# A change to a kernel

A Trainium2 kernel in Tile. Each change is traced through the code before it is run; then its result is given, and at the end why.

## The inputs

From the reference program:

~~~python
kernel_name = 'mk_gnn_resnorm_d1_gnn_r8_36cd62'
_drawn_inputs = setup_inputs
def setup_inputs(seed: int=0):
    np.random.seed(seed)
    _w = jnp.asarray
    def _rec_inputs():
        import jax
        import jax.numpy as jnp
        _gk = jax.random.key(seed)
        x = -0.000202 + 1 * jax.random.normal(jax.random.fold_in(_gk, 1), (12500, 128), jnp.float32)
        _s = jax.random.randint(jax.random.fold_in(_gk, 2), (100000,), 0, 12500, jnp.int32)
        _d = jax.random.randint(jax.random.fold_in(_gk, 3), (100000,), 0, 12500, jnp.int32)
        _loop = jnp.arange(12500, dtype=jnp.int32)
        src = jnp.concatenate([_s, _d, _loop])
        dst = jnp.concatenate([_d, _s, _loop])
        _o = jnp.argsort(dst, stable=True)
        src = src[_o]
        dst = dst[_o]
        edge_attr_128 = -4.21973e-05 + 0.999841 * jax.random.normal(jax.random.fold_in(_gk, 11), (212500, 128), jnp.float32)
        return (x, src, dst, edge_attr_128)
    x, src, dst, edge_attr_128 = _rec_inputs()
    def _L0_gnn_setup():
        import jax, jax.numpy as jnp
        import numpy as np
        NUM_HEADS = 8
        BN_EPS = 1e-05
        ATTN_EPS = 1e-06
        key = jax.random.key(seed)
        N, E, D = (6250, 75000, 128)
        ks = jax.random.split(key, 7)
        s = 1.0 / np.sqrt(D).astype(np.float32)
        return {'x': jax.random.normal(ks[0], (N, D), jnp.float32), 'edge_attr': jax.random.normal(ks[1], (E, D), jnp.float32), 'WQ': jax.random.normal(ks[2], (D, D), jnp.float32) * s, 'WK': jax.random.normal(ks[3], (D, D), jnp.float32) * s, 'WV': jax.random.normal(ks[4], (D, D), jnp.float32) * s, 'WE': jax.random.normal(ks[5], (D, D), jnp.float32) * s, 'bn_gamma': jnp.ones((D,), jnp.float32), 'bn_beta': jnp.zeros((D,), jnp.float32), 'edge_index': jax.random.randint(ks[6], (2, E), 0, N, dtype=jnp.int32)}
    _L0_gnn_all = _L0_gnn_setup()
    _L0_gnn_in = {k: v for k, v in _L0_gnn_all.items() if k in ('WQ', 'WK', 'WV', 'WE', 'bn_gamma', 'bn_beta')}
    del _L0_gnn_all
    return {'x': x, 'src': src, 'dst': dst, 'edge_attr_128': edge_attr_128, 'L0_gnn_WQ': _L0_gnn_in['WQ'], 'L0_gnn_WK': _L0_gnn_in['WK'], 'L0_gnn_WV': _L0_gnn_in['WV'], 'L0_gnn_WE': _L0_gnn_in['WE'], 'L0_gnn_bn_gamma': _L0_gnn_in['bn_gamma'], 'L0_gnn_bn_beta': _L0_gnn_in['bn_beta']}
def setup_inputs(seed=0):
    import zlib
    import numpy as np
    out = dict(_drawn_inputs(seed))
    spreads = {'L0_gnn_bn_gamma': (1.0, 0.2), 'L0_gnn_bn_beta': (0.0, 0.1)}
    factors = {}
    for name, (base, spread) in spreads.items():
        noise = np.random.default_rng([zlib.crc32(name.encode()), seed]).standard_normal(out[name].shape)
        drawn = base * np.exp(spread * noise) if base else spread * noise
        out[name] = jnp.asarray(drawn.astype(out[name].dtype))
    for name, factor in factors.items():
        out[name] = (out[name] * factor).astype(out[name].dtype)
    return out
~~~

## The kernel

This version passes the check below. Parts that the changes do not touch are left out, as marked.

~~~python
from contextlib import ExitStack
import concourse.bass as bass
import concourse.tile as tile
from concourse import mybir
from concourse.bass import ds
from concourse._compat import with_exitstack
F32 = mybir.dt.float32
BF16 = mybir.dt.bfloat16
U8 = mybir.dt.uint8
I32 = mybir.dt.int32
AF = mybir.ActivationFunctionType
OP = mybir.AluOpType
AX = mybir.AxisListType
ET = mybir.EngineType
P = 128
H = 8
DH = 16
W = P + H
G = 8
U = 4
WN = 64
CH = 512
NSLOT = 8
NX = 8
EARLY = 3
RUN = 64
ROWS = P
FIRST_ROW = 8
LATE = 8
ROW_LAG = 2
SP_ROWS = 8
WORDS = 4
RQ = 4
NSEM = 6
LAST = [3, 2]
def plan(N, T):
# ... lines 37 to 43 left out
    for j, c in enumerate(cuts[1:]):
        need = (c + (64 if c < N - CH else 24)) * T
        g = next((g for g, t in enumerate(starts) if t * N >= need), None)
        if g is not None:
# ... lines 48 to 50 left out
def row_plan(sizes):
    full, n = sizes.count(U) // 2, SP_ROWS
    groups, end = [], P
    while FIRST_ROW + -(-end // n) - 1 + ROW_LAG < full:
        groups.append(max(NX, FIRST_ROW + -(-end // n) - 1 + ROW_LAG))
        end += P
    assert sorted(set(groups)) == groups
    return groups
def row_groups(sizes):
    return [2 * g for g in row_plan(sizes)]
# ... lines 61 to 76 left out
    beta: bass.AP,
    thr: bass.AP,
    out: bass.AP,
    slow_only: bool = False,
):
    nc = tc.nc
    N, D = out.shape
    T = src.shape[1]
    NW = dstb.shape[1]
    usizes, ustarts, cuts, due, _ = plan(N, T)
    NG = NW // 2
    sizes = [usizes[2 * g] + usizes[2 * g + 1] for g in range(NG)]
    starts = [ustarts[2 * g] for g in range(NG)]
    NCH = len(cuts) - 1
    assert D == P and NW == len(usizes)
    ctx.enter_context(tc.manual_schedule())
    consts = ctx.enter_context(tc.tile_pool(name="consts", bufs=1))
    dram = ctx.enter_context(tc.tile_pool(name="dram", bufs=1, space=bass.MemoryType.DRAM))
    rows = ctx.enter_context(tc.tile_pool(name="rows", bufs=1))
    lps = ExitStack()
    pps = ExitStack()
    psp = pps.enter_context(tc.tile_pool(name="psum", bufs=1, space=bass.MemoryType.PSUM))
    wp = lps.enter_context(tc.tile_pool(name="work", bufs=2))
    tps = ExitStack()
    tab = tps.enter_context(tc.tile_pool(name="table", bufs=1))
    late = []
    kvd = dram.tile([N, 2 * P], F32, name="kvd")
    relT = dram.tile([T, P], BF16, name="relT")
    small_ps = psp.tile([P, 4, P], F32, name="ps_m", bufs=1)
    sum_ps = psp.tile([P, 4 * P], F32, name="ps_a", bufs=1)
    iota_ps, spare_ps = small_ps[:, 2, :], sum_ps[:, W:W + P]
    def exp_ps(g):
        c = (g % 2) * G * H
        return small_ps[:, 3, c:c + G * H].rearrange("p (t h) -> p t h", h=H)
    nxg = min(NX, sum(k == G for k in sizes))
    srcs = consts.tile([P, T], I32, name="srcs")
    nc.scalar.dma_start(srcs[:, :nxg * G], src[:, :nxg * G])
    w_kv = consts.tile([P, 2 * P], F32, name="w_kv")
    nc.sync.dma_start(w_kv[:, :P], wk)
    nc.sync.dma_start(w_kv[:, P:], wv)
    hx = consts.tile([P, N + P], F32, name="hx")
    cut = RUN * U
    loaded = [0]
    def load_xT(upto):
        while loaded[0] < min(upto, N):
            c = loaded[0]
            n = min(512 if c < 1024 else 1024, N - c)
            nc.sync.dma_start(hx[:, c:c + n], xT[:, c:c + n])
            loaded[0] += n
    load_xT(1024)
    base_i = consts.tile([P, NW], I32, name="base_i")
    rel_i = consts.tile([P, T], I32, name="rel_i")
    rel = rel_i.bitcast(F32)
    w_q = consts.tile([P, P], F32, name="w_q")
    w_e = consts.tile([P, P], F32, name="w_e")
    gb = consts.tile([P, 2], F32, name="gb")
    def load_rest():
        nc.scalar.dma_start(base_i, bass.AP(tensor=dstb.tensor, offset=dstb.offset, ap=[[0, P], [1, NW]]))
        nc.scalar.dma_start(rel_i[:, :cut], dst[:, :cut])
        nc.scalar.dma_start(w_q, wq)
        nc.scalar.dma_start(w_e, we)
        nc.scalar.dma_start(srcs[:, nxg * G:cut], src[:, nxg * G:cut])
    def load_last():
        load_row_ids()
        nc.scalar.dma_start(rel_i[:, cut:], dst[:, cut:])
        nc.scalar.dma_start(srcs[:, cut:], src[:, cut:])
        nc.scalar.dma_start(gb[:, 0:1], gamma)
        nc.scalar.dma_start(gb[:, 1:2], beta)
    io_i = wp.tile([P, 4, P], I32, name="xt", bufs=2)[:, 0, :]
    nc.gpsimd.iota(io_i, pattern=[[1, P]], base=0, channel_multiplier=0)
    pi_i = consts.tile([P, 1], I32, name="pi_i")
    nc.gpsimd.iota(pi_i, pattern=[[0, 1]], base=0, channel_multiplier=1)
    nc.vector.tensor_copy(iota_ps, io_i)
    piota = consts.tile([P, 1], F32, name="piota")
    nc.vector.tensor_copy(piota, pi_i)
    ident = consts.tile([P, P], F32, name="ident")
    nc.vector.tensor_scalar(ident, iota_ps, piota, None, op0=OP.is_equal)
    wiota = consts.tile([P, 1], F32, name="wiota")
    nc.vector.tensor_copy(wiota[:WN], piota[:WN])
    nc.vector.tensor_scalar(wiota[WN:], piota[WN:], float(-WN), None, op0=OP.add)
    cent = consts.tile([P, P], F32, name="cent")
    nc.vector.tensor_scalar(cent, ident, -1.0 / P, None, op0=OP.add)
    ones = consts.tile([P, 1], F32, name="ones")
    nc.vector.memset(ones, 1.0)
    ones_row = consts.tile([1, P], F32, name="ones_row")
    nc.vector.memset(ones_row, 1.0)
    eps = consts.tile([P, 1], F32, name="eps")
    nc.vector.memset(eps, 1e-5)
    nc.vector.memset(hx[:, N:], 0.0)
    stats = consts.tile([P, NCH, 6], F32, name="stats")
    KV, XG, SLOT, PAIR = {}, {}, {}, {}
    free = list(range(NSLOT))
    pending = list(range(nxg, NG))
    table = [False]
    steady = [False]
    def slot(i):
        return rows.tile([P, 2 * G * P], F32, name=f"slot{i}")
    first = slot(NSLOT).rearrange("p (h c d) -> p h c d", h=2, d=2 * P)
    def table_tile(q):
        return first[:, q % 4] if q % 4 < 2 else tab.tile([P, 4, 2 * P], F32, name="t", bufs=2)
    def kv_view(g, t):
        SLOT[g] = t[0]
        v = t[1].rearrange("p (g d) -> p g d", d=2 * P)
        KV[g] = lambda a, b, c, n=P: (v[:, a:b, c:c + n] if g not in by_row or b < G else
                                      by_row[g][:, :, c:c + n])
    def gather(out, table, e):
        return nc.gpsimd.indirect_dma_start(out=out, out_offset=None, in_=table,
                                            in_offset=bass.IndirectOffsetOnAxis(ap=srcs[:, e:e + 1], axis=0))
    queued = []
    def issue(n=0):
        while len(queued) > n:
            f, *a = queued.pop(0)
            f(*a)
    def pace(step):
        if queued:
            f, *a = queued.pop(0)
            tc.add_manual_dep(f(*a).ins, step.ins.name,
                              mybir.DependencyInfo(mybir.DependencyClass.Sync, mybir.DependencyReason.DATA),
                              reason="pace")
# ... lines 196 to 210 left out
    rows_in = [tc.alloc_semaphore(f"rows_in{i}") for i in range(NSEM)]
    row_ids = consts.tile([P, blocks * cols], I32, name="row_ids")
    nc.vector.memset(row_ids, 0)
    kvb = kvd.bitcast(U8).rearrange("n d -> (n d)")
    def parts(g, a, b):
        return [(a, b - 1), (b - 1, b)] if g in by_row and b == G else [(a, b)]
    def load_row_ids():
        for p, c, m, w, at in row_loads:
            nc.scalar.dma_start(row_ids[p:p + m, c:c + w], bass.AP(
                tensor=rsrc.tensor, offset=rsrc.offset + at, ap=[[n, m], [1, w]]))
    def fetch_rows(g):
        if g not in fill:
            return
        q = fill[g]
        c = q // P * cols
        _, offs = nc.values_load_multi_w_load_instructions(
            row_ids[q % P:q % P + 1, c:c + cols], engines=(ET.SP,), min_val=0, max_val=(N - 1) * 8 * P,
            skip_runtime_bounds_check_because="node ids")
        for r, off in zip(range(q * n, min(q * n + n, tot)), offs):
            k = row_tiles[r // P]
            if r % P == 0:
                by_row[k] = rows.tile([P, 1, 2 * P], F32, name="byrow", bufs=2)
            d = nc.sync.dma_start(by_row[k][r % P:r % P + 1, 0, :].bitcast(U8), kvb[ds(off, 8 * P)].unsqueeze(0))
            d.then_inc(rows_in[r // P % NSEM], 16)
            tc.no_tile_sem_insts.add(d.ins.name)
            tc.add_to_no_dep_group(f"rows{k}", d.ins)
    def rows_there(g):
        k = row_tiles.index(g)
        w = nc.vector.wait_ge(rows_in[k % NSEM], 16 * P * (k // NSEM + 1))
        tc.declare_fence(w.ins, group=f"rows{g}")
    def own(g, a, b, step):
        if g in by_row and b == G and b - a == 1:
            tc.declare_no_dep(step.ins, group=f"rows{g}", reason="the semaphore of the rows")
    def load_kv():
        while free and pending and table[0]:
            g = pending.pop(0)
            i = free.pop(0)
            kv_view(g, (i, slot(i)))
            for j in range(sizes[g] - (g in by_row)):
                queued.append((gather, KV[g](j, j + 1, 0, 2 * P).rearrange("p a d -> p (a d)"), kvd,
                               starts[g] + j))
            if not steady[0]:
                issue()
# ... lines 254 to 264 left out
    def evac(o, i, act=None):
        turn[0] += 1
        if act or (act is None and turn[0] % 2):
            return nc.scalar.activation(o, i, AF.Copy)
        return nc.vector.tensor_copy(o, i)
    def wide():
        t = psp.tile([P, 4, P], F32, name=("ps_e", "ps_q")[turn[0] % 2], bufs=2)
        return t.rearrange("p (a b) d -> p a (b d)", b=2)
    def turned():
        return psp.tile([P, 4, P], F32, name="ps_t", bufs=2)
    XT = {}
    def turn_x(g, a, act=None):
        XT[g, a] = wp.tile([P, 4, P], F32, name="xt", bufs=2)
        ps = turned()
        for j in range(4):
            nc.tensor.transpose(ps[:, j, :], XG[g][:, a + j, :], ident)
        evac(XT[g, a], ps, act)
    def project(g, a, ps_kv, act=None):
        for c in (0, 2):
            ps = ps_kv()
            for j in (0, 1):
                nc.tensor.matmul(ps[:, j, :], XT[g, a][:, c + j, :], w_kv, start=True, stop=True)
            evac(KV[g](a + c, a + c + 2, 0, 2 * P), ps, act)
        if a and (g % 2 or g == nxg - 1):
            free.append(PAIR[g // 2])
            load_kv()
    def within(f, g):
        return f(g) if 0 <= g < NG else None
    runs = []
    for w, k in enumerate(usizes):
        if runs and runs[-1][2] == k and runs[-1][1] - runs[-1][0] < RUN:
            runs[-1][1] = w + 1
        else:
            runs.append([w, w + 1, k])
    def vw(a, r):
        return a[:, ustarts[r[0]]:ustarts[r[0]] + (r[1] - r[0]) * r[2]].rearrange("p (g k) -> p g k", k=r[2])
    def bc(a, r):
        return a[:, r[0]:r[1], None].to_broadcast([P, r[1] - r[0], r[2]])
    base_f = consts.tile([P, NW], F32, name="base_f")
    lim = consts.tile([P, NW], F32, name="lim")
    keep = consts.tile([P, NG], F32, name="keep")
    carry = consts.tile([P, NG], F32, name="carry")
    def locate():
        nc.vector.tensor_copy(base_f, base_i)
        nc.vector.tensor_sub(lim[:, :NW - 1], base_f[:, 1:], base_f[:, :NW - 1])
        nc.vector.memset(lim[:, NW - 1:], float(P))
        of = lim.rearrange("p (g h) -> p g h", h=2)
        for h in (0, 1):
            r = slice(h * WN, (h + 1) * WN)
            nc.vector.tensor_scalar(keep[r], of[r, :, h], wiota[r], None, op0=OP.is_gt)
            nc.vector.tensor_scalar(carry[r], of[r, :, h], wiota[r], None, op0=OP.is_equal)
        nc.vector.tensor_scalar(lim, lim, WN - 0.5, None, op0=OP.min)
    def place(r):
        nc.vector.tensor_copy(vw(rel, r), vw(rel_i, r))
        nc.vector.tensor_tensor(vw(rel, r), vw(rel, r), bc(base_f, r), op=OP.subtract)
        end = ustarts[r[0]] + (r[1] - r[0]) * r[2]
        for t in range(ustarts[r[0]], end, P):
            n = min(P, end - t)
            ps = spare_ps
            nc.tensor.transpose(ps[:n], rel[:, t:t + n], ident)
            row = wp.tile([P, P], BF16, name="relrow", bufs=2)
            nc.vector.tensor_copy(row[:n], ps[:n])
            nc.scalar.dma_start(relT[t:t + n, :], row[:n])
    RB = {}
    def load_quad(q):
        t = late[0].tile([P, RQ, U * P], BF16, name="rbq", bufs=2)
        for h in (0, 1):
            at = ustarts[2 * RQ * q + h] * P
            nc.sync.dma_start(t[h * WN:(h + 1) * WN], bass.AP(
                tensor=relT.tensor, offset=relT.offset + at, ap=[[0, WN], [G * P, RQ], [1, U * P]]))
        for k in range(RQ):
            RB[RQ * q + k] = t[:, k, :]
    quads = range(-(-2 * LATE // RQ), sizes.count(G) // RQ)
    def load_rel(g):
        if g // RQ in quads:
            return
        RB[g] = wp.tile([P, U * P], BF16, name="rb", bufs=3)
        for h in (0, 1):
            t, n = ustarts[2 * g + h], usizes[2 * g + h]
            nc.sync.dma_start(RB[g][h * WN:(h + 1) * WN, :n * P],
                              bass.AP(tensor=relT.tensor, offset=relT.offset + t * P, ap=[[0, WN], [1, n * P]]))
    mv = consts.tile([P, 2], F32, name="mv")
    ab = consts.tile([P, 2], F32, name="ab")
    flat = stats.rearrange("p c k -> p (c k)")
    NPRE = NCH - 3
    pre = consts.tile([P, 3], F32, name="pre")
    nc.vector.memset(pre[:, 0:1], 1.0)
    npre = consts.tile([P, 3], F32, name="npre")
    nc.vector.memset(npre, float(cuts[NPRE]))
    nc.vector.memset(npre[:, 1:2], 1.0)
    def norm_first():
        nc.vector.bn_aggr(pre[:, 1:3], stats[:, :NPRE, :])
        nc.vector.tensor_tensor(stats[:, NPRE - 1, 3:6], pre, npre, op=OP.mult)
    def norm_scale(at=0):
        nc.vector.bn_aggr(mv, flat[:, at:])
        nc.scalar.activation(ab[:, 0:1], mv[:, 1:2], AF.Sqrt, bias=eps)
        nc.vector.reciprocal(ab[:, 0:1], ab[:, 0:1])
        nc.vector.tensor_mul(ab[:, 0:1], ab[:, 0:1], gb[:, 0:1])
    def norm_shift():
        nc.vector.tensor_mul(ab[:, 1:2], ab[:, 0:1], mv[:, 0:1])
        nc.vector.tensor_sub(ab[:, 1:2], gb[:, 1:2], ab[:, 1:2])
    warm = consts.tile([P, 1], F32, name="warm")
    bad = consts.tile([P, len(runs) + 1], F32, name="bad")
    bad_i = consts.tile([1, 1], I32, name="bad_i")
    def check(i):
        if i < len(runs):
            tmp = wp.tile([P, 4, P], F32, name="xt", bufs=2).rearrange("p a b -> p (a b)")[:, :RUN * U] \
                .rearrange("p (g k) -> p g k", k=U)
            r = runs[i]
            v = tmp[:, :r[1] - r[0], :r[2]]
            nc.vector.tensor_tensor(v, vw(rel, r), bc(lim, r), op=OP.is_gt)
            nc.vector.scalar_tensor_tensor(v, vw(rel, r), 0.0, v, op0=OP.is_lt, op1=OP.add,
                                           accum_out=bad[:, i:i + 1])
        elif i == len(runs):
            t, thr_s = (wp.tile([P, 4, P], F32, name="xt", bufs=2).rearrange("p a b -> p (a b)")[0:1, :NW]
# ... lines 380 to 385 left out
        elif i == len(runs) + 1:
            t = wp.tile([P, 1], F32, name="bad1", bufs=1)
            nc.vector.tensor_reduce(t, bad, axis=AX.X, op=OP.add)
            if slow_only:
                nc.vector.memset(t, 1.0)
            ps = spare_ps
            nc.tensor.matmul(ps[0:1, 0:1], t, ones, start=True, stop=True)
            nc.vector.tensor_copy(bad_i, ps[0:1, 0:1])
    B4 = 4 * P
    NY = -(-N // B4)
    XR = {}
    todo = list(range(NY))
    def width(i):
        return min(B4, N - i * B4)
    def load_x():
        t = slot(free.pop(0))
        for k in range(4):
            if todo:
                i = todo.pop(0)
                XR[i] = t[:, k * B4:(k + 1) * B4]
                nc.sync.dma_start(XR[i][:, :width(i)], xT[:, i * B4:i * B4 + width(i)])
    EA, OH, OT, Q3, XW, BASE, MSG, QE, OS, AT, AGG, WT, PW = ({} for _ in range(13))
    def nt(g):
        return sizes[g]
    def halves(g):
        return [(0, usizes[2 * g]), (usizes[2 * g], nt(g))]
    def load(g):
        n = nt(g)
        EA[g] = wp.tile([P, G, P], F32, name="ea", bufs=3)
        nc.sync.dma_start(EA[g][:, :n, :].rearrange("p a b -> p (a b)"),
                          eaT[:, starts[g] * P:(starts[g] + n) * P])
    def project_main(g):
        half = [table_tile(2 * (g % 2) + a) for a in (0, 1)]
        KV[g] = lambda a, b, c, n=P: half[a // 4][:, a % 4:a % 4 + b - a, c:c + n]
        turn_x(g, 0, True)
        turn_x(g, 4, True)
        yield
        for a in (0, 4):
            project(g, a, lambda: turned().rearrange("p (a b) d -> p a (b d)", b=2), True)
            yield
    def q_window(g):
        if g not in BASE:
            n = 2 if g % 2 == 0 and g + 1 < NG else 1
            _, at = nc.values_load_multi_w_load_instructions(
                base_i[0:1, 2 * g:2 * (g + n)], engines=(ET.Activation,), min_val=0, max_val=N,
                skip_runtime_bounds_check_because="node ids")
            for k in range(n):
                BASE[g + k] = at[2 * k:2 * k + 2]
        XW[g] = wp.tile([P, P], F32, name="xw", bufs=8)
        for h in (0, 1):
            nc.scalar.activation(XW[g][:, h * WN:(h + 1) * WN], hx[:, ds(BASE[g][h], WN)], AF.Copy)
    def onehot(g):
        n, m = usizes[2 * g], usizes[2 * g + 1]
        t = wp.tile([P, U * P + U * WN], F32, name="oh", bufs=2)
        one = t[:, :n * P].rearrange("p (a b) -> p a b", b=P)
        two = t[:, U * P:U * P + m * WN].rearrange("p (a b) -> p a b", b=WN)
        OH[g] = [one[:, j, :] for j in range(n)] + [two[:, j, :] for j in range(m)]
        r = rel[:, starts[g]:starts[g] + nt(g)]
        nc.vector.tensor_tensor(one, iota_ps[:, None, :].to_broadcast([P, n, P]),
                                r[:, :n, None].to_broadcast([P, n, P]), op=OP.is_equal)
        nc.vector.tensor_scalar(one[:, :, WN], r[:, :n], lim[:, 2 * g:2 * g + 1], None, op0=OP.is_equal)
        nc.vector.tensor_tensor(two, iota_ps[:, None, :WN].to_broadcast([P, m, WN]),
                                r[:, n:, None].to_broadcast([P, m, WN]), op=OP.is_equal)
    def turned_onehot(g):
        OT[g] = wp.tile([P, U * P], BF16, name="ot", bufs=2)
        if usizes[2 * g] == usizes[2 * g + 1] == U:
            nc.vector.tensor_scalar(OT[g], RB[g], wiota, None, op0=OP.is_equal)
        else:
            for h in (0, 1):
                r, m = slice(h * WN, (h + 1) * WN), usizes[2 * g + h] * P
                nc.vector.tensor_scalar(OT[g][r, :m], RB[g][r, :m], wiota[r], None, op0=OP.is_equal)
    PQ, QR = {}, {}
    def q_mm(g):
        PQ[g] = small_ps[:, 0, :]
        return nc.tensor.matmul(PQ[g], XW[g], w_q, start=True, stop=True)
    def q_hi(g):
        Q3[g] = wp.tile([P, 3, P], BF16, name="q3", bufs=2)
        nc.scalar.activation(Q3[g][:, 0, :], PQ[g], AF.Copy, scale=0.25)
    def q_mid(g):
        QR[g] = wp.tile([P, P], F32, name="qr", bufs=1)
        nc.vector.scalar_tensor_tensor(QR[g], PQ[g], 0.25, Q3[g][:, 0, :], op0=OP.mult, op1=OP.subtract)
        nc.scalar.activation(Q3[g][:, 1, :], QR[g], AF.Copy)
    def q_lo(g):
        nc.vector.tensor_sub(Q3[g][:, 2, :], QR[g], Q3[g][:, 1, :])
    EH = {}
    def eh_mm(g):
        EH[g] = []
        for a, b in halves(g):
            eh = psp.tile([P, U * P], F32, name="ps_e", bufs=2)[:, :(b - a) * P]
            nc.tensor.matmul(eh, w_e, EA[g][:, a:b, :].rearrange("p a b -> p (a b)"), start=True, stop=True)
            EH[g].append(eh)
    def eh_out(g):
        WT[g] = []
        for h, (a, b) in enumerate(halves(g)):
            t = wp.tile([P, U * P], F32, name="wt", bufs=2)
            nc.scalar.activation(t[:, :(b - a) * P], EH[g][h], AF.Copy)
            WT[g].append(t)
    def qe_mm(g):
        QE[g] = [psp.tile([P, U * P], F32, name="ps_q", bufs=2)[:, :(b - a) * P] for a, b in halves(g)]
        for k in range(3):
            for h, (a, b) in enumerate(halves(g)):
                r = slice(h * WN, (h + 1) * WN)
                nc.tensor.matmul(QE[g][h], Q3[g][r, k, :], OT[g][r, :(b - a) * P], start=(k == 0), stop=(k == 2))
    def ehqe(g):
        eh_mm(g)
        eh_out(g)
        qe_mm(g)
    def both(g, h):
        a, b = halves(g)[h]
        t = WT[g][h][:, :(b - a) * P]
        nc.vector.tensor_tensor(t, t, QE[g][h], op=OP.mult)
    def turn_back(g):
        PW[g] = []
        for h, (a, b) in enumerate(halves(g)):
            ps = turned()
            for j in range(b - a):
                nc.tensor.transpose(ps[:, j, :], WT[g][h][:, j * P:(j + 1) * P], ident)
            PW[g].append(ps)
    PR, SS, RZ = {}, {}, {}
    def products(g, hs=(0, 1)):
        if 0 in hs:
            PR[g] = wp.tile([P, G, P], F32, name="p", bufs=1)
        for i in hs:
            a, b = halves(g)[i]
            for c, d in parts(g, a, b):
                if d - c == 1 and g in by_row:
                    rows_there(g)
                step = nc.vector.tensor_tensor(PR[g][:, c:d, :], KV[g](c, d, 0), PW[g][i][:, c - a:d - a, :], op=OP.mult)
                own(g, c, d, step)
    def scores(g, h=None):
        a, b = (0, nt(g)) if h is None else halves(g)[h]
        if not h:
            SS[g] = wp.tile([P, G, H], F32, name="s", bufs=1)
        nc.vector.tensor_reduce(SS[g][:, a:b, :], PR[g][:, a:b, :].rearrange("p t (h d) -> p t h d", d=DH),
                                axis=AX.X, op=OP.add)
    def clip_exp(g, h=None):
        a, b = (0, nt(g)) if h is None else halves(g)[h]
        if not h:
            MSG[g] = wp.tile([P, G, W], F32, name="msg", bufs=2)
        s = SS[g][:, a:b, :]
        nc.vector.tensor_scalar(s, s, 5.0, -5.0, op0=OP.min, op1=OP.max)
        nc.scalar.activation(exp_ps(g)[:, a:b, :], s, AF.Exp)
        nc.scalar.activation(MSG[g][:, a:b, P:], s, AF.Exp)
    def message(g, h=None):
        if h is not None:
            ranges = parts(g, *halves(g)[h])
        else:
            ranges = halves(g) if g < nxg and g not in SLOT else parts(g, 0, sizes[g])
        for a, b in ranges:
            step = nc.vector.tensor_tensor(
                MSG[g][:, a:b, :P].rearrange("p t (h d) -> p t h d", d=DH),
                KV[g](a, b, P).rearrange("p t (h d) -> p t h d", d=DH),
                exp_ps(g)[:, a:b, :, None].to_broadcast([P, b - a, H, DH]), op=OP.mult)
            own(g, a, b, step)
        if g in SLOT and h != 0:
            free.append(SLOT[g])
            load_kv()
    def gather_sum(g):
        AGG[g] = sum_ps[:, :W]
        n = usizes[2 * g]
        for j in [*range(n - 1), *range(n, nt(g)), n - 1]:
            if g and j == n - 1:
                nc.tensor.matmul(AGG[g][0:1, :], carry[WN:, g - 1:g], OS[g - 1][WN:], start=False, stop=False)
            nc.tensor.matmul(AGG[g][WN if j >= n else 0:], OH[g][j], MSG[g][:, j, :], start=(j == 0),
                             stop=(j == n - 1))
    def sums_out(g):
        OS[g] = wp.tile([P, W], F32, name="os", bufs=2)
        nc.scalar.activation(OS[g], AGG[g], AF.Copy)
    def denom(g):
        RZ[g] = wp.tile([P, H], F32, name="rz", bufs=2)
        nc.vector.tensor_scalar(RZ[g], OS[g][:, P:], 1e-6, None, op0=OP.add)
    def recip(g):
        nc.vector.reciprocal(RZ[g], RZ[g])
    def attn(g):
        AT[g] = wp.tile([P, P], F32, name="at", bufs=1)
        nc.vector.scalar_tensor_tensor(
            AT[g].rearrange("p (h d) -> p h d", d=DH), OS[g][:, :P].rearrange("p (h d) -> p h d", d=DH),
            keep[:, g:g + 1], RZ[g][:, :, None].to_broadcast([P, H, DH]), op0=OP.mult, op1=OP.mult)
    NEW = {}
    def add_x(g):
        NEW[g] = ps = (psp.tile([P, 4, P], F32, name="ps_t", bufs=2)[:, 0, :] if NG - 3 <= g < NG - 1 else
                       small_ps[:, 1, :])
        nc.tensor.matmul(ps, AT[g], ident, start=True, stop=False)
        return nc.tensor.matmul(ps, ident, XW[g], start=False, stop=True)
    def x_out(g):
        for h in (0, 1):
            nc.scalar.activation(hx[:, ds(BASE[g][h], WN)], NEW[g][:, h * WN:(h + 1) * WN], AF.Copy)
    def bn_part(j):
        nc.vector.bn_stats(stats[:, j, :], hx[:, cuts[j]:cuts[j + 1]])
    NB = -(-N // P)
    def table_rows(b):
        t = table_tile(b // 4)
        for q in range(b, min(b + 4, NB), 2):
            ps = wide()
            m = min(2, NB - q)
            for i in range(m):
                n = min(P, N - (q + i) * P)
                nc.tensor.matmul(ps[:n, i, :], hx[:, (q + i) * P:(q + i) * P + n], w_kv, start=True, stop=True)
            fl = min(m, N // P - q)
            if fl:
                step = evac(t[:, q - b:q - b + fl, :], ps[:, :fl, :])
            if fl < m:
                nc.vector.tensor_copy(t[:n, q - b + fl, :], ps[:n, fl, :])
        full = min(4, N // P - b)
        if full > 0:
            nc.sync.dma_start(kvd[b * P:(b + full) * P, :].rearrange("(c p) d -> p c d", p=P), t[:, :full, :])
        if b + 4 > N // P and N % P:
            r0 = N // P * P
            nc.sync.dma_start(kvd[r0:N, :], t[:N - r0, N // P - b, :])
        while len(queued) > max(0, nxg * G - 11 - 12 * (b // 4 + 1) // 5):
            pace(step)
    NQ = -(-NB // 4)
    early = min(EARLY, nxg)
    piece = {}
    for k in range(2 * early):
        piece.setdefault(3 + k * (NQ - 4) // (2 * early), []).append((k // 2, 4 * (k % 2)))
    def both_halves(g):
        both(g, 0)
        both(g, 1)
    steps = [[(locate,)], [(place, runs[0])], [], [(q_mm, 0), (q_hi, 0)],
             [(q_mid, 0), (load_rel, 0)], [(q_lo, 0), (load, 0)], [(q_mm, 1), (q_hi, 1), (load_rel, 1)],
             [(q_mid, 1)], [(q_lo, 1), (load_rel, 2)], [(load, 1)], [(turned_onehot, 0)],
             [(turned_onehot, 1)]]
    first_step = NQ - len(steps) - 5
    assert first_step > 3 and max(piece) < first_step + 14
    windows = {first_step + 2: (0, 1), first_step + 8: (2,)}
    for q in range(NQ):
        for w in windows.get(q, ()):
            q_window(w)
        load_xT((q + 5) * 4 * P)
        if q == 2:
            load_rest()
        for g, a in piece.get(q, []):
            if a == 0:
                i = free.pop(0)
                kv_view(g, (i, slot(i)))
            turn_x(g, a)
        table_rows(4 * q)
        for g, a in piece.get(q, []):
            project(g, a, wide)
        k = q - first_step
        if 0 <= k < len(steps):
            for f, *a in steps[k]:
                f(*a)
    while queued:
        f, *a = queued.pop(0)
        f(*a)
    table[0] = True
    load_kv()
    ehqe(0)
    q_mm(2)
    q_hi(2)
    both_halves(0)
    q_mid(2)
    turn_back(0)
    ehqe(1)
    within(load, 2)
    turned_onehot(2)
    load_rel(3)
    q_window(3)
    load_rel(4)
    load(3)
    done = set()
    first_check, every = NG // 8, max(1, NG // (2 * len(runs) + 4))
    assert first_check + every * (len(runs) + 1) < NG
    steady[0] = True
    def bn_parts(a, b):
        for w in range(a, b):
            for j in due.get(w, []):
                bn_part(j)
                done.add(j)
    AHEAD = [0, 1, 2, 3, 4, 5, 6, 12, 18]
    RING = ["ps_e", "ps_e", "ps_q", "ps_q", "ps_t", "ps_t", "ps_a", "ps_m"]
    def blocks(i):
        n = width(i)
        return [(k, min(P, n - k * P)) for k in range(-(-n // P))]
    def part_of_x(i, ps):
        for k, m in blocks(i):
            nc.tensor.matmul(ps[:m, k, :], XR[i][:, k * P:k * P + m], cent, start=(k == 0), stop=False)
    PX = {}
    def ahead(i):
        if i in AHEAD:
            r = RING[i % len(RING)]
            PX[i] = psp.tile([P, 4, P], F32, name=r, bufs=RING.count(r))
            part_of_x(i, PX[i])
    def within_checks(g):
        if g >= first_check and (g - first_check) % every == 0:
            check((g - first_check) // every)
    def share(g):
        denom(g)
        recip(g)
        attn(g)
    for g in range(NG - 2):
        within(load, g + 4)
        within(load_rel, g + 5)
        if (g + 6) % RQ == 0 and (g + 6) // RQ in quads:
            load_quad((g + 6) // RQ)
        fetch_rows(g)
        within(products, g)
        within(q_lo, g + 2)
        within(both_halves, g + 1)
        if g + 1 < nxg and g + 1 not in SLOT:
            for _ in project_main(g + 1):
                pass
        step = within(add_x, g - 3)
        step = within(q_mm, g + 3) or step
        if step is not None and queued and g >= LATE + 4:
            pace(step)
        issue()
        within(x_out, g - 3)
        within(q_window, g + 4)
        within(q_hi, g + 3)
        within(gather_sum, g - 1)
        within(eh_mm, g + 2)
        within(turn_back, g + 1)
        within(scores, g)
        within(clip_exp, g)
        within(sums_out, g - 1)
        within(denom, g - 2)
        within(recip, g - 2)
        within(attn, g - 2)
        within(turned_onehot, g + 3)
        within(onehot, g)
        within(q_mid, g + 3)
        within(eh_out, g + 2)
        within(qe_mm, g + 2)
        within(message, g)
        if g == NG - 3:
            onehot(g + 1)
        if g == 2:
            load_last()
        if g == 4:
            nc.vector.tensor_scalar(row_ids, row_ids, 8 * P, None, op0=OP.mult)
        for r in runs[1:]:
            if g == max(4, r[0] // 2 - 12):
                place(r)
        within_checks(g)
        while free and todo and not pending:
            load_x()
        bn_parts(2 * g - 5, 2 * g - 3)
        if g == NG - 5:
            assert done >= set(range(NPRE))
            norm_first()
        if g == LATE - 1:
            tps.close()
            late.append(tps.enter_context(tc.tile_pool(name="late", bufs=1)))
        if g == LATE - 2:
            free.append(NSLOT)
            load_kv()
    last = NG - 1
    g = last - 1
    assert not any(k >= g for k in fill)
    within_checks(g)
    within_checks(last)
    flag = [nc.values_load(bad_i[0:1, 0:1], min_val=0, max_val=1 << 20,
                           skip_runtime_bounds_check_because="a count")]
    denom(g - 2)
    recip(g - 2)
    products(g, (0,))
    both_halves(last)
    attn(g - 2)
    gather_sum(g - 1)
    sums_out(g - 1)
    step = add_x(g - 3)
    if queued:
        pace(step)
    issue()
    x_out(g - 3)
    products(g, (1,))
    turn_back(last)
    add_x(g - 2)
    scores(g)
    clip_exp(g)
    x_out(g - 2)
    ahead(0)
# ... lines 761 to 764 left out
    while free and todo:
        load_x()
    gather_sum(g)
    sums_out(g)
    onehot(last)
    products(last, (0,))
    scores(last, 0)
    clip_exp(last, 0)
    products(last, (1,))
    add_x(g - 1)
    x_out(g - 1)
    ahead(2)
    scores(last, 1)
    clip_exp(last, 1)
    message(last, 0)
    message(last, 1)
    nc.scalar.activation(warm, eps, AF.Sqrt)
    gather_sum(last)
    bn_parts(2 * g - 5, 2 * g - 1)
    share(g)
    add_x(g)
    sums_out(last)
    x_out(g)
    ahead(3)
# ... lines 789 to 807 left out
    def last_stage(fin, bank, PX):
        Y, PY, V = {}, {}, {}
        pick = fin.tile([P, P], BF16, name="pick", bufs=1)
# ... lines 811 to 813 left out
        shift = fin.tile([P, P], BF16, name="shift", bufs=1)
        scaled_cent = fin.tile([P, P], F32, name="scaled_cent", bufs=1)
        def residual(i):
            c, n = i * B4, width(i)
            if i in AHEAD:
                return
            Y[i] = fin.tile([P, B4], F32, name="y", bufs=8)
            y, h = Y[i][:, :n], hx[:, c:c + n]
            if i in on_vector:
                nc.vector.scalar_tensor_tensor(y, h, ab[:, 0:1], XR[i][:, :n], op0=OP.mult, op1=OP.add)
            else:
                nc.gpsimd.tensor_scalar(y, h, ab[:, 0:1], ab[:, 1:2], op0=OP.mult, op1=OP.add)
                nc.gpsimd.tensor_tensor(y, y, XR[i][:, :n], op=OP.add)
        def split_shift():
            ps = bank(7)[:65, 0, :]
            nc.tensor.matmul(ps, ab[:, 1:2].to_broadcast([P, 65]), cent, start=True, stop=True)
            rest = fin.tile([P, P], F32, name="rest", bufs=1)
            mid = fin.tile([P, P], BF16, name="mid", bufs=1)
            nc.scalar.activation(shift[:65], ps, AF.Copy)
            nc.vector.tensor_sub(rest[:65], ps, shift[:65])
            residual(8)
            nc.scalar.activation(mid[:65], rest[:65], AF.Copy)
            nc.scalar.activation(shift[32:33], mid[32:33], AF.Copy)
            nc.vector.tensor_sub(shift[64:65], rest[64:65], mid[64:65])
        def centred(i):
            PY[i] = ps = PX[i] if i in PX else bank(i)
            c, full = i * B4, i in AHEAD
            if i == 0:
# ... lines 842 to 848 left out
            if i < 2:
                nc.tensor.matmul(ps, ab[:, 1:2].to_broadcast([P, P]), cent[:, None, :].to_broadcast([P, 4, P]),
                                 start=False, stop=True)
            elif full or i in on_vector:
                nc.tensor.matmul(ps, pick[:65], shift[:65, None, :].to_broadcast([65, 4, P]), start=not full,
                                 stop=full)
            if not full:
                whole = i in on_vector
                for k, m in blocks(i):
                    nc.tensor.matmul(ps[:m, k, :], Y[i][:, k * P:k * P + m], cent, start=not whole,
                                     stop=(k == 3 or not whole))
        def spread(p):
            nb = len(blocks(p[-1]))
            return V[p[0]][:, :len(p), :nb, 0]
        def variance(p):
            v = fin.tile([P, 2, 4, 1], F32, name="v", bufs=4)
# ... lines 865 to 867 left out
            for h, i in sorted(enumerate(p), key=lambda e: e[1] not in by_reduce):
                if i in by_reduce:
                    sq4 = fin.tile([P, 4, P], F32, name="sq4", bufs=2)
                    nc.scalar.activation(sq4, PY[i], AF.Square, scale=P ** -0.5)
                    nc.vector.tensor_reduce(v[:, h, :, 0], sq4, axis=AX.X, op=OP.add)
                else:
                    sq = fin.tile([P, P], F32, name="sq")
                    for k, m in blocks(i):
                        nc.scalar.activation(sq[:m], PY[i][:m, k, :], AF.Square, scale=P ** -0.5,
                                             accum_out=v[:m, h, k, :])
            nc.scalar.activation(spread(p), spread(p), AF.Sqrt, bias=eps)
        def scaled(p):
            v = V[p[0]]
            nc.vector.reciprocal(spread(p), spread(p))
            o = fin.tile([P, 2, 4, P], F32, name="o")
            for h, i in enumerate(p):
                bl = blocks(i)
                c, fb = i * B4, sum(m == P for _, m in bl)
                if fb:
                    nc.vector.tensor_tensor(o[:, h, :fb, :], PY[i][:, :fb, :],
                                            v[:, h, :fb, :].to_broadcast([P, fb, P]), op=OP.mult)
                    (nc.scalar if i == NY - 2 else nc.sync).dma_start(
                        out[c:c + fb * P, :].rearrange("(c p) d -> p c d", p=P), o[:, h, :fb, :])
                for k, m in bl[fb:]:
                    nc.vector.tensor_scalar(o[:m, h, k, :], PY[i][:m, k, :], v[:m, h, k, :], None, op0=OP.mult)
                    nc.scalar.dma_start(out[c + k * P:c + k * P + m, :], o[:m, h, k, :])
        nc.vector.tensor_scalar(scaled_cent, cent, ab[:, 0:1], None, op0=OP.mult)
        norm_shift()
        residual(7)
        for i in range(len(pairs) + 5):
            for f, k in ((residual, i), (centred, i - 2), (variance, i - 2), (scaled, i - 3)):
                if 0 <= k < len(pairs):
                    if f in (residual, centred):
                        for c in pairs[k]:
                            if c not in Y or f == centred:
                                f(c)
                    else:
                        f(pairs[k])
                    if f == scaled and k == 0:
                        residual(9)
    with tc.tile_pool(name="fin", bufs=3) as fin:
        last_stage(fin, lambda i: psp.tile([P, 4, P], F32, name=RING[i % 8], bufs=RING.count(RING[i % 8])), PX)
    pps.close()
    with tc.If(flag[0] != 0):
        any_order(tc, N, T, hx, xT, src, dst, eaT, w_q, w_e, kvd, dram, ident, stats, cuts)
        norm_scale()
        with tc.tile_pool(name="fin", bufs=3) as fin, \
                tc.tile_pool(name="fps", bufs=8, space=bass.MemoryType.PSUM) as fps:
            last_stage(fin, lambda i: fps.tile([P, 4, P], F32, name="ps_y", bufs=8), {})
def any_order(tc, N, T, hx, xT, src, dst, eaT, w_q, w_e, kvd, dram, ident, stats, cuts):
    nc = tc.nc
    NB = -(-N // P)
    qd = dram.tile([NB * P + P, P], F32, name="qd")
    acc = dram.tile([NB * P + P, W], F32, name="acc")
    with tc.tile_pool(name="ao", bufs=1) as ap, \
            tc.tile_pool(name="ao_ps", bufs=1, space=bass.MemoryType.PSUM) as pp:
        nc.sync.dma_start(hx[:, :N], xT)
        zero = ap.tile([P, W], F32, name="zero")
        nc.vector.memset(zero, 0.0)
        for b in range(NB + 1):
            nc.sync.dma_start(acc[b * P:(b + 1) * P, :], zero)
            qs = ap.tile([P, P], F32, name="qs", bufs=2)
            if b < NB:
                n = min(P, N + P - b * P)
                ps = pp.tile([P, P], F32, name="ps_q", bufs=2)
                nc.tensor.matmul(ps[:n], hx[:, b * P:b * P + n], w_q, start=True, stop=True)
                nc.vector.tensor_copy(qs[:n], ps[:n])
            else:
                nc.vector.memset(qs, 0.0)
            nc.sync.dma_start(qd[b * P:(b + 1) * P, :], qs)
        si = ap.tile([P, 1], I32, name="si")
        di = ap.tile([P, 1], I32, name="di")
        df = ap.tile([P, 1], F32, name="df")
        ea = ap.tile([P, P], F32, name="ea1")
        kv = ap.tile([P, 2 * P], F32, name="kv1")
        qe = ap.tile([P, P], F32, name="qe1")
        ac = ap.tile([P, W], F32, name="ac1")
        sel = ap.tile([P, P], F32, name="sel")
        s = ap.tile([P, H], F32, name="s1")
        msg = ap.tile([P, W], F32, name="msg1")
        with tc.For_i(0, T) as t:
# ... lines 949 to 958 left out
            dt = pp.tile([P, P], F32, name="ps_d")
            nc.tensor.transpose(dt, df.to_broadcast([P, P]), ident)
            nc.vector.tensor_scalar(sel, dt, df, None, op0=OP.is_equal)
            eh = pp.tile([P, P], F32, name="ps_e1")
            nc.tensor.matmul(eh, ea, w_e, start=True, stop=True)
            nc.vector.scalar_tensor_tensor(qe, qe, 0.25, kv[:, :P], op0=OP.mult, op1=OP.mult)
            nc.vector.tensor_tensor(qe, qe, eh, op=OP.mult)
            nc.vector.tensor_reduce(s, qe.rearrange("p (h d) -> p h d", d=DH), axis=AX.X, op=OP.add)
            nc.vector.tensor_scalar(s, s, 5.0, -5.0, op0=OP.min, op1=OP.max)
            nc.scalar.activation(msg[:, P:], s, AF.Exp)
            nc.vector.tensor_tensor(
                msg[:, :P].rearrange("p (h d) -> p h d", d=DH), kv[:, P:].rearrange("p (h d) -> p h d", d=DH),
                msg[:, P:, None].to_broadcast([P, H, DH]), op=OP.mult)
            sm = pp.tile([P, W], F32, name="ps_s")
            nc.tensor.matmul(sm, sel, msg, start=True, stop=True)
# ... lines 974 to 976 left out
        for b in range(NB):
            n = min(P, N - b * P)
            a = ap.tile([P, W], F32, name="a", bufs=2)
            nc.sync.dma_start(a, acc[b * P:(b + 1) * P, :])
            r = ap.tile([P, H], F32, name="r", bufs=2)
            nc.vector.tensor_scalar(r, a[:, P:], 1e-6, None, op0=OP.add)
            nc.vector.reciprocal(r, r)
            at = ap.tile([P, P], F32, name="at1", bufs=2)
            nc.vector.tensor_tensor(
                at.rearrange("p (h d) -> p h d", d=DH), a[:, :P].rearrange("p (h d) -> p h d", d=DH),
                r[:, :, None].to_broadcast([P, H, DH]), op=OP.mult)
            ps = pp.tile([P, P], F32, name="ps_q", bufs=2)
            nc.tensor.transpose(ps, at, ident)
# ... lines 990 to 992 left out
def lay_out(x, src, dst, edge_attr_128, L0_gnn_WQ, L0_gnn_WK, L0_gnn_WV, L0_gnn_WE, L0_gnn_bn_gamma,
            L0_gnn_bn_beta):
    import numpy as np
    x, src, dst, ea = (np.asarray(a) for a in (x, src, dst, edge_attr_128))
    N, E = x.shape[0], src.shape[0]
    T = -(-E // P)
    sizes, starts, _, _, thr = plan(N, T)
    def tiles(a, fill):
        p = np.full((T * P,), fill, np.int32)
        p[:E] = a
        return np.ascontiguousarray(p.reshape(T, P).T)
# ... lines 1004 to 1021 left out
def kernel(**inputs):
# ... lines 1023 to 1025 left out
    N = np.asarray(inputs["x"]).shape[0]
    arrays = lay_out(**inputs)
    nc = bacc.Bacc("TRN2", target_bir_lowering=False, num_devices=1)
    args = [nc.dram_tensor(k, a.shape, mybir.dt.from_np(a.dtype), kind="ExternalInput").ap()
            for k, a in arrays.items()]
    args.append(nc.dram_tensor("out", (N, P), F32, kind="ExternalOutput").ap())
# ... lines 1032 to 1036 left out
~~~

## The check

Each version is built for the chip and then run in the instruction-level simulator with its race detector on. The run must end, and the outputs must be finite and agree with the reference within bounds. A version can fail by a data race, a semaphore race, a deadlock, NaN or inf, wrong values, a read of memory that it has not written, or a refusal by the build. The simulator fills memory that was never written with NaN and refuses most reads of bytes that still belong to an earlier tile. Tile gives a tile its slot at its first write; tiles of one tag take their slots in the order in which the code first writes them, while other ready work may be reordered; a deadlock over slots is found when the kernel is built.

## Change 1, to the kernel above

~~~diff
--- before.py
+++ after.py
@@ -104,7 +104,7 @@
     relT = dram.tile([T, P], BF16, name="relT")
     small_ps = psp.tile([P, 4, P], F32, name="ps_m", bufs=1)
     sum_ps = psp.tile([P, 4 * P], F32, name="ps_a", bufs=1)
-    iota_ps, spare_ps = small_ps[:, 2, :], sum_ps[:, W:W + P]
+    iota_ps, spare_ps = small_ps[:, 2, :], sum_ps[:, W + P:W + 2 * P]
     def exp_ps(g):
         c = (g % 2) * G * H
         return small_ps[:, 3, c:c + G * H].rearrange("p (t h) -> p t h", h=H)
@@ -158,8 +158,6 @@
     nc.vector.tensor_scalar(cent, ident, -1.0 / P, None, op0=OP.add)
     ones = consts.tile([P, 1], F32, name="ones")
     nc.vector.memset(ones, 1.0)
-    ones_row = consts.tile([1, P], F32, name="ones_row")
-    nc.vector.memset(ones_row, 1.0)
     eps = consts.tile([P, 1], F32, name="eps")
     nc.vector.memset(eps, 1e-5)
     nc.vector.memset(hx[:, N:], 0.0)
@@ -454,16 +452,20 @@
             for h in (0, 1):
                 r, m = slice(h * WN, (h + 1) * WN), usizes[2 * g + h] * P
                 nc.vector.tensor_scalar(OT[g][r, :m], RB[g][r, :m], wiota[r], None, op0=OP.is_equal)
-    PQ, QR = {}, {}
+    PQ, QS, QR = {}, {}, {}
     def q_mm(g):
-        PQ[g] = small_ps[:, 0, :]
+        PQ[g] = sum_ps[:, W:W + P]
         return nc.tensor.matmul(PQ[g], XW[g], w_q, start=True, stop=True)
+    def q_out(g):
+        QS[g] = wp.tile([P, P], F32, name="qs", bufs=2)
+        nc.scalar.activation(QS[g], PQ[g], AF.Copy, scale=0.25)
     def q_hi(g):
         Q3[g] = wp.tile([P, 3, P], BF16, name="q3", bufs=2)
-        nc.scalar.activation(Q3[g][:, 0, :], PQ[g], AF.Copy, scale=0.25)
+        nc.scalar.activation(Q3[g][:, 0, :], QS[g], AF.Copy)
+    def q_rest(g):
+        QR[g] = QS[g]
+        nc.vector.tensor_sub(QR[g], QS[g], Q3[g][:, 0, :])
     def q_mid(g):
-        QR[g] = wp.tile([P, P], F32, name="qr", bufs=1)
-        nc.vector.scalar_tensor_tensor(QR[g], PQ[g], 0.25, Q3[g][:, 0, :], op0=OP.mult, op1=OP.subtract)
         nc.scalar.activation(Q3[g][:, 1, :], QR[g], AF.Copy)
     def q_lo(g):
         nc.vector.tensor_sub(Q3[g][:, 2, :], QR[g], Q3[g][:, 1, :])
@@ -564,7 +566,7 @@
     NEW = {}
     def add_x(g):
         NEW[g] = ps = (psp.tile([P, 4, P], F32, name="ps_t", bufs=2)[:, 0, :] if NG - 3 <= g < NG - 1 else
-                       small_ps[:, 1, :])
+                       small_ps[:, 1, :] if g == NG - 1 else sum_ps[:, W + P:W + 2 * P])
         nc.tensor.matmul(ps, AT[g], ident, start=True, stop=False)
         return nc.tensor.matmul(ps, ident, XW[g], start=False, stop=True)
     def x_out(g):
@@ -602,9 +604,10 @@
     def both_halves(g):
         both(g, 0)
         both(g, 1)
-    steps = [[(locate,)], [(place, runs[0])], [], [(q_mm, 0), (q_hi, 0)],
-             [(q_mid, 0), (load_rel, 0)], [(q_lo, 0), (load, 0)], [(q_mm, 1), (q_hi, 1), (load_rel, 1)],
-             [(q_mid, 1)], [(q_lo, 1), (load_rel, 2)], [(load, 1)], [(turned_onehot, 0)],
+    steps = [[(locate,)], [(place, runs[0])], [], [(q_mm, 0), (q_out, 0), (q_hi, 0)],
+             [(q_rest, 0), (q_mid, 0), (load_rel, 0)], [(q_lo, 0), (load, 0)],
+             [(q_mm, 1), (q_out, 1), (q_hi, 1), (load_rel, 1)],
+             [(q_rest, 1), (q_mid, 1)], [(q_lo, 1), (load_rel, 2)], [(load, 1)], [(turned_onehot, 0)],
              [(turned_onehot, 1)]]
     first_step = NQ - len(steps) - 5
     assert first_step > 3 and max(piece) < first_step + 14
@@ -634,8 +637,10 @@
     load_kv()
     ehqe(0)
     q_mm(2)
+    q_out(2)
     q_hi(2)
     both_halves(0)
+    q_rest(2)
     q_mid(2)
     turn_back(0)
     ehqe(1)
@@ -643,8 +648,12 @@
     turned_onehot(2)
     load_rel(3)
     q_window(3)
+    q_window(4)
+    q_mm(3)
+    q_out(3)
     load_rel(4)
     load(3)
+    onehot(0)
     done = set()
     first_check, every = NG // 8, max(1, NG // (2 * len(runs) + 4))
     assert first_check + every * (len(runs) + 1) < NG
@@ -681,37 +690,37 @@
         if (g + 6) % RQ == 0 and (g + 6) // RQ in quads:
             load_quad((g + 6) // RQ)
         fetch_rows(g)
+        within(q_hi, g + 3)
         within(products, g)
+        within(denom, g - 2)
         within(q_lo, g + 2)
+        within(recip, g - 2)
+        within(scores, g)
+        within(clip_exp, g)
+        within(turned_onehot, g + 3)
         within(both_halves, g + 1)
         if g + 1 < nxg and g + 1 not in SLOT:
             for _ in project_main(g + 1):
                 pass
         step = within(add_x, g - 3)
-        step = within(q_mm, g + 3) or step
+        step = within(q_mm, g + 4) or step
         if step is not None and queued and g >= LATE + 4:
             pace(step)
         issue()
+        within(gather_sum, g - 1)
         within(x_out, g - 3)
-        within(q_window, g + 4)
-        within(q_hi, g + 3)
-        within(gather_sum, g - 1)
+        within(q_out, g + 4)
+        within(sums_out, g - 1)
+        within(q_window, g + 5)
         within(eh_mm, g + 2)
         within(turn_back, g + 1)
-        within(scores, g)
-        within(clip_exp, g)
-        within(sums_out, g - 1)
-        within(denom, g - 2)
-        within(recip, g - 2)
+        within(qe_mm, g + 2)
+        within(eh_out, g + 2)
         within(attn, g - 2)
-        within(turned_onehot, g + 3)
-        within(onehot, g)
+        within(q_rest, g + 3)
         within(q_mid, g + 3)
-        within(eh_out, g + 2)
-        within(qe_mm, g + 2)
         within(message, g)
-        if g == NG - 3:
-            onehot(g + 1)
+        within(onehot, g + 1)
         if g == 2:
             load_last()
         if g == 4:
~~~

### Trace

**Step 1, the hunks.**
- `spare_ps` moves from columns 136:264 to 264:392 of `sum_ps` (bank `ps_a`).
- `ones_row` (512 bytes per partition) goes.
- `q_mm` writes `sum_ps[:, 136:264]` instead of `small_ps[:, 0, :]`. New `q_out` fills tag `qs` (2 bufs), `q_hi` reads it, and new `q_rest` subtracts in place. Tag `qr` goes.
- `add_x` writes `sum_ps[:, 264:392]`, except for NG-3 and NG-2 (`ps_t`) and NG-1 (`small_ps[:, 1, :]`).
- The prologue adds `q_out`, `q_rest`, `q_window(4)`, `q_mm(3)`, `q_out(3)` and `onehot(0)`.
- The loop is reordered: q projection and window one group earlier, `onehot(g + 1)`, and scores and exp before the sums.

**Step 2, space and names.** `sum_ps` has 512 fp32 columns, one bank, and 264+128 = 392 fits. `qs` adds 1024 bytes; `qr` and `ones_row` give back 512 each, so the pools change by nothing in total (`qs` is in `work`, `ones_row` was in `consts`). No printed line reads `ones_row`. The diff keeps the unprinted lines, and they are not guessed at.

**Step 3, can another group's start flag break `gather_sum`?** The bank now holds AGG (0:136), PQ (136:264) and NEW or spare (264:392). The Trainium skill's PSUM page says a first matmul clears the bits of the whole bank on its quadrants, so two groups open at once on the same quadrants of one bank, each with its own start flag, would lose sums. PE order on this bank in trip g is: both `add_x(g-3)` matmuls, `q_mm(g+4)`, then all of `gather_sum(g-1)`. `tc.manual_schedule()` governs the order, and each group's matmuls are emitted together with no `sum_ps` matmul between them. `place` and `check` emit single-instruction groups after that. In the tail, `gather_sum(g - 1)` ends before `add_x(g - 3)`. No group is open when another starts.

`x_out(g-3)` now reads NEW after `gather_sum` has cleared the bank's bits. The same page says only bits are cleared and the data stays readable, and the columns are disjoint.

**Step 4, overwritten PSUM data.**
- PQ has one place. `q_mm(3)`, `q_out(3)` come before the loop; trip 0 then writes PQ[4] and reads it in `q_out(4)`. In general `q_out(g+4)` precedes `q_mm(g+5)`.
- NEW[g-3] is read by `x_out` in its own trip, before any `place(r)` writes the same columns at the end of that trip.
- The vector copy in `place` precedes the next `add_x`.
- AGG[g-2] was read by `sums_out(g-2)` in trip g-1.

Engine pairs on the bank all go through the one tile `sum_ps`, so Tile orders them by bank. The ACT read and the PE write cannot meet.

**Step 5, the q chain.** Is each value made before use?
- Group 2: `q_mm`, `q_out`, `q_hi`, `q_rest`, `q_mid` in the prologue; `q_lo(2)` and `qe_mm(2)` in trip 0.
- Group 3: QS before the loop, `q_hi(3)`, `q_rest(3)`, `q_mid(3)` in trip 0, `q_lo(3)` and `qe_mm(3)` in trip 1.
- Last group: `q_mm` in trip NG-5, `q_hi` in NG-4, `q_lo` and `qe_mm` in NG-3, the final trip.

`qs` slots: QS[g+4] takes the slot of QS[g+2], whose last reader `q_lo(g+2)` stands earlier in trip g. QS[3] takes that of QS[1], finished by `(q_lo, 1)`. `q3` slots: Q3[g+3] takes Q3[g+1], last read by `qe_mm(g+1)` in trip g-1; Q3[2] follows `ehqe(0)`.

Values: hi = bf16(0.25q), the rest is 0.25q − hi, as before. The in-place `tensor_sub` has identical input and output patterns and follows `q_hi`, whose result it reads. Operands start at partition 0.

**Step 6, windows.** `q_window(4)` sets BASE[4] and BASE[5]. XW has 8 slots: XW[g+5] takes XW[g-3], whose last reader `add_x(g-3)` is earlier in trip g. At g = 3, XW[8] follows `add_x(0)`. This fits with nothing spare.

Does the earlier read of `hx` see changed nodes? `x_out(g-3)` still precedes the read, and fewer outputs precede a given window than before. Nodes outside `keep` get old x back, and a later window starts at its own base, so it picks up no updated node of an earlier group.

The live base values grow: at odd g, groups g-2 to g+6, 18 values against 16. The Trainium skill does not say how many registers an engine has.

**Step 7, the other slot tags.**
- `oh` (2): OH[g+1] takes OH[g-1], consumed by `gather_sum(g-1)` earlier in trip g. Trip NG-3 makes OH[NG-2], so the removed special case is covered. `onehot(last)` comes after `gather_sum` of NG-3.
- `onehot(g+1)` needs `rel`: `place(r)` runs 12 groups ahead.
- `msg` (2): `clip_exp(g)` takes MSG[g-2], read in trip g-1; `gather_sum(g-1)` uses the other.
- `p`, `s` (1): `products`, `scores`, `clip_exp` stay in order within a trip.
- `ot` (2): OT[g+3] takes OT[g+1], read by `qe_mm(g+1)` in trip g-1.
- `wt`: `eh_out(g+2)` follows both `both_halves(g+1)` and `turn_back(g+1)`.
- `ps_q`: `qe_mm(g+2)` follows `both_halves(g+1)`. `ps_e`: EH[g+1] was read in trip g-1.
- `os`, `rz` (2): OS[g-1] takes OS[g-3], read by `attn(g-3)` and `gather_sum(g-2)` in trip g-1.
- `at` (1): `attn(g-2)` follows `add_x(g-3)`.

**Step 8, the tail's `at` slot.** `attn(g - 2)` (group NG-4) is written before `add_x(g - 3)`, which reads AT[NG-5]. Does the new bank close a cycle? DVE waits for `add_x(NG-5)`. That waits, through the bank, for `sums_out(NG-3)`, and so for `gather_sum(NG-3)`. Of its inputs, OH[NG-3], MSG[NG-3] and OS[NG-4] are all made in the loop, and `carry` before it. OS[NG-3] takes OS[NG-5], whose readers are also in the loop. Nothing there needs a vector instruction at or after `attn(NG-4)`; no cycle.

**Step 9, release of the two fixed banks.** The last uses are `sums_out(last)` for `sum_ps` and the last group's `x_out`, still in `small_ps`. `add_x` of NG-4 and its `x_out` come earlier. `ahead(6)` and `bank(7)` thus wait for the same final accesses.

**Step 10, row fetches.** `rows_there` still precedes the product that reads the fetched rows on the vector queue, and `message` stays after it in the same trip. The fence arrangement keeps its order.

**Step 11, weighing.** No fault follows from the printed lines. The riskiest new access is the shared `sum_ps` bank with three users; it is closed by the contiguous PE groups and by single-tile bank ordering. What remains open is register count and unprinted uses. The forecast is that the version passes.

Verdict before the run: it passes the check (chance of passing: 88 in 100).

### Result

The version passed the check.

## Why change 1 passed

A near version deadlocked:

~~~text
DeadlockException: Deadlock detected!
Tile slot2_1413 (needed by I-1419, InstDMACopy from kernel.py::181) is waiting for a slot of tag 'slot2' (without tag= or offset=, a tile's tag is its name) of pool 'rows' (bufs=1); all of that tag's slots are held by slot2_116.
Tile ea_1355 (needed by I-1356, InstDMACopy from kernel.py::413) is waiting for a slot of tag 'ea' (without tag= or offset=, a tile's tag is its name) of pool 'work' (bufs=3); all of that tag's slots are held by ea_1047, ea_1211, ea_943.
[cut]
~~~

From that version to this one:

~~~diff
--- before.py
+++ after.py
@@ -697,5 +697,4 @@
         within(recip, g - 2)
         within(scores, g)
-        within(attn, g - 2)
         within(clip_exp, g)
         within(turned_onehot, g + 3)
@@ -718,4 +717,5 @@
         within(qe_mm, g + 2)
         within(eh_out, g + 2)
+        within(attn, g - 2)
         within(q_rest, g + 3)
         within(q_mid, g + 3)
~~~

The easiest place to break is `attn`'s single slot, tag `at` with `bufs=1`: `attn(g-2)` cannot write until `add_x(g-3)` has read the previous tile.

The change moves `within(clip_exp, g)` above `project_main(g + 1)`, and ScalarE runs in queue order. `project_main`'s matmuls need the `evac` copies that `turn_x(g, 0, True)` sends to ScalarE. Those copies now stand behind the Exp of `clip_exp(g)`, which needs its vector clip.

The near version puts `attn(g-2)` before that clip. From g = 3, while `g + 1 < nxg` still calls `project_main`, a ring closes. `attn(1)` waits for `add_x(0)`, which stands on TensorE behind `project_main(4)`. That waits for the copies, the Exp and the clip, and the clip stands behind `attn(1)`.

Here `within(attn, g - 2)` follows `within(eh_out, g + 2)`, so the clip goes first.

The message is cut and names only `slot2` and `ea`. Both are likely downstream: loads waiting for tiles whose readers never ran. The diff, which moves only `attn`, pins the cause better than those names. The rule comes from the code's queue order and slot count.

On a chip. No chip run of this version is shown, and a pass in the simulator leaves that open.

The trace in hindsight. The forecast was right. The nearest deciding step is 7: "`attn(g-2)` follows `add_x(g-3)`". That is true and concerns the right slot. It does not follow the ring through `project_main`, ScalarE and the clip; step 8 traces that kind of cycle only for the tail, where no `project_main` runs. Program order alone is not the deciding rule, since the passing tail itself writes `attn(g - 2)` before `add_x(g - 3)`. Recounted: 392 of 512 columns, `qs` 1024 bytes against 512 and 512, 18 base values against 16. Step 9, and step 2 on `ones_row`, rest partly on left-out lines. The pass settles step 6's doubt about registers for this build, and that no unprinted use broke it.

To carry over. When a reorder moves work on a tile with `bufs=1`, follow the in-order queues from the waiting writer to the reader that frees its slot. Include trips that run extra work, such as `project_main` here.
